# A change to a kernel

A Trainium2 kernel in raw Bass. Each change is traced through the code before it is run; then its result is given, and at the end why.

## The inputs

From the reference program:

~~~python
kernel_name = 'mk_prb_d1_jaxref_r8_15db8b'
_drawn_inputs = setup_inputs
def setup_inputs(seed: int=0):
    np.random.seed(seed)
    _w = jnp.asarray
    def _L0_attn_setup():
        import jax, jax.numpy as jnp
        import numpy as np
        B, S, D, H = (4, 256, 128, 16)
        DK = D // H
        def apply_rope(x, pos, inv_freq):
            sincos = pos[:, :, None].astype(jnp.float32) * inv_freq
            sin = jnp.repeat(jnp.sin(sincos), 2, axis=-1)[:, None]
            cos = jnp.repeat(jnp.cos(sincos), 2, axis=-1)[:, None]
            x_rot = jnp.stack([-x[..., 1::2], x[..., ::2]], axis=-1).reshape(x.shape)
            return x * cos + x_rot * sin
        key = jax.random.key(seed)
        ks = jax.random.split(key, 5)
        scale = 1.0 / np.sqrt(D)
        x = jax.random.normal(ks[0], (B, S, D), dtype=jnp.float32)
        W_q = jax.random.normal(ks[1], (D, D), dtype=jnp.float32) * scale
        W_k = jax.random.normal(ks[2], (D, D), dtype=jnp.float32) * scale
        W_v = jax.random.normal(ks[3], (D, D), dtype=jnp.float32) * scale
        W_o = jax.random.normal(ks[4], (D, D), dtype=jnp.float32) * scale
        return {'x': x, 'W_q': W_q, 'W_k': W_k, 'W_v': W_v, 'W_o': W_o}
    _L0_attn_in = _L0_attn_setup()
    def _L0_ffn_setup():
        import jax, jax.numpy as jnp
        import numpy as np
        E, K, D, F = (8, 2, 128, 512)
        EPS = 1e-06
        B, S = (2, 128)
        key = jax.random.key(seed)
        ks = jax.random.split(key, 6)
        s_in = 1.0 / np.sqrt(D)
        s_mid = 1.0 / np.sqrt(F)
        return {'x': jax.random.normal(ks[0], (B, S, D), dtype=jnp.float32), 'Wg': jax.random.normal(ks[1], (D, E), dtype=jnp.float32) * s_in, 'gamma': jnp.ones((E, D), dtype=jnp.float32), 'beta': jnp.zeros((E, D), dtype=jnp.float32), 'W1': jax.random.normal(ks[2], (E, D, F), dtype=jnp.float32) * s_in, 'b1': jnp.zeros((E, F), dtype=jnp.float32), 'W2': jax.random.normal(ks[3], (E, F, D), dtype=jnp.float32) * s_mid, 'b2': jnp.zeros((E, D), dtype=jnp.float32)}
    _L0_ffn_in = _L0_ffn_setup()
    _d = {'L0_attn_x': _L0_attn_in['x'], 'L0_attn_W_q': _L0_attn_in['W_q'], 'L0_attn_W_k': _L0_attn_in['W_k'], 'L0_attn_W_v': _L0_attn_in['W_v'], 'L0_attn_W_o': _L0_attn_in['W_o'], 'L0_ffn_Wg': _L0_ffn_in['Wg'], 'L0_ffn_gamma': _L0_ffn_in['gamma'], 'L0_ffn_beta': _L0_ffn_in['beta'], 'L0_ffn_W1': _L0_ffn_in['W1'], 'L0_ffn_b1': _L0_ffn_in['b1'], 'L0_ffn_W2': _L0_ffn_in['W2'], 'L0_ffn_b2': _L0_ffn_in['b2']}
    _x0 = _d['L0_attn_x']
    _d['L0_attn_x'] = jax.random.normal(jax.random.fold_in(jax.random.key(seed), 1), (4, 1024, 128), dtype=_x0.dtype)
    del _x0
    return _d
def setup_inputs(seed=0):
    import zlib
    import numpy as np
    out = dict(_drawn_inputs(seed))
    spreads = {'L0_ffn_gamma': (1.0, 0.2),
     'L0_ffn_beta': (0.0, 0.316),
     'L0_ffn_b1': (0.0, 0.319),
     'L0_ffn_b2': (0.0, 0.1)}
    factors = {}
    for name, (base, spread) in spreads.items():
        noise = np.random.default_rng([zlib.crc32(name.encode()), seed]).standard_normal(out[name].shape)
        drawn = base * np.exp(spread * noise) if base else spread * noise
        out[name] = jnp.asarray(drawn.astype(out[name].dtype))
    for name, factor in factors.items():
        out[name] = (out[name] * factor).astype(out[name].dtype)
    return out
~~~

## The kernel

This version passes the check below. Parts that the changes do not touch are left out, as marked.

~~~python
import math
from contextlib import ExitStack
import numpy as np
import concourse.bass as bass
from concourse import mybir
F32 = mybir.dt.float32
F32R = mybir.dt.float32r
BF16 = mybir.dt.bfloat16
I32 = mybir.dt.int32
U32 = mybir.dt.uint32
ALU = mybir.AluOpType
ACT = mybir.ActivationFunctionType
AX = mybir.AxisListType
P = 128
B, S, D = 4, 1024, 128
H, DK = 16, 8
E, F = 8, 512
T = B * S // P
TB = S // P
CH = 512
KB = S // P
FC = F // P
VW = DK + 1
QUADS = H // 4 * B
PER_QUAD = 2 * KB
PER_BATCH = 4 * PER_QUAD
STEPS = B * PER_BATCH
UNITS = 4
COPIES = 4
HIGH_BITS = -4096
ROPE_ORDER = ((0, 0), (0, 1), (1, 1), (1, 0))
SLOT_TILES = 72
TILE_BUFFERS = 4
SCATTER_LAG = TILE_BUFFERS + 2
NAME_FROM = 5
FIRST_ROW = 2 * TB * NAME_FROM
GROUP = 8
GROUPS = 2 * T // GROUP
W_LEN = F + F + FC + 2 + D
W2_AT, B1_AT, GA_AT, BE_AT, B2_AT = F, 2 * F, 2 * F + FC, 2 * F + FC + 1, 2 * F + FC + 2
LATE_E = 4
SCALE = 1.0 / math.sqrt(DK)
SAFE = 60.0
SWAPPED = [i ^ 1 for i in range(32)]
WO_AT, COLUMNS_AT = 3, 5
TURN_AT = {6: (1, 0), 7: (1, 1), 9: (2, 0), 11: (2, 1), 13: (3, 0), 15: (3, 1)}
VALUES_AT = {7 + k: (1 + k // 4, k % 4) for k in range(4 * (B - 1))}
TOP_AT = {4: 0, 11: 1, 15: 2, 19: 3}
XH_AT = 18
ROUTE_AT, RANKS_AT, PLACE_AT, SLOTS_AT = 20, 21, 23, 24
MARK_AT = {27 + 2 * g: g for g in range(GROUPS)}
INVERT_AT = {30 + 2 * g: g for g in range(GROUPS)}
TOKENS_AT = 46
PLAIN_AT = {46 + 2 * r: (1, r) for r in range(4)}
PLAIN_AT.update({PER_BATCH * b + 37 + 4 * r: (b + 1, r) for b in range(1, B - 1) for r in range(4)})
SPLIT_AT = {n + 1: piece for n, piece in PLAIN_AT.items()}
SQUARE_AT = {n + 3: piece for n, piece in PLAIN_AT.items()}
PROJECT_AT = {PER_BATCH * (b + 1) + 3 + 2 * h: (b, h) for b in range(B - 1) for h in range(2)}
PROJECT_AT[STEPS - 4] = (B - 1, 0)
FFN_FROM, DENSE_TILES = 54, 0
FREE_STEPS = [n for n in range(FFN_FROM, STEPS) if n not in PLAIN_AT and n not in PROJECT_AT]
FIRST, SECOND, WEIGHTS_AT = {}, {}, {}
used = 0
for t in range(SLOT_TILES):
    FIRST[FREE_STEPS[used]] = t
    used += t < SLOT_TILES - DENSE_TILES
    SECOND[FREE_STEPS[used]] = t - 1
    WEIGHTS_AT[FREE_STEPS[used]] = t + 2
    used += 1
SECOND[FREE_STEPS[used]] = SLOT_TILES - 1
SECOND = {n: t for n, t in SECOND.items() if t >= 0}
WEIGHTS_AT = {n: t for n, t in WEIGHTS_AT.items() if t < SLOT_TILES}
LEAVES_BANK = [n for n in SECOND if n not in FIRST and n % KB]
NORM_AT = {min(n for n in LEAVES_BANK if n >= max(m for m in SQUARE_AT if SQUARE_AT[m][0] == b) + 1): b
           for b in range(1, B)}
FLAG_AT = {min(m for m in LEAVES_BANK if m >= n + 2): b for n, b in NORM_AT.items()}
BRANCH_AT = 61
LOAD_AT = max(SECOND) + 2
MERGE_AT = {LOAD_AT + 8 + 5 * b: b for b in range(B)}
def bank_uses():
    count, use = [0, 0], {}
    def take(k, *piece):
        count[k] += 1
        use[piece] = count[k]
    take(0, "turn", 0, 0)
    take(1, "turn", 0, 1)
    take(0, "norm", 0)
    take(0, "bound", 0)
    for n in range(STEPS):
        if n == WO_AT:
            take(0, "wo")
        if n == COLUMNS_AT:
            take(1, "rows")
        if n in TURN_AT:
            take(0, "turn", *TURN_AT[n])
        if n in VALUES_AT:
            take(1, "values", *VALUES_AT[n])
        if n == RANKS_AT:
            take(1, "ranks")
        if n == min(INVERT_AT):
            take(1, "tokens")
        if n in PLAIN_AT:
            take(0, "plain", *PLAIN_AT[n])
        if n in NORM_AT:
            take(0, "norm", NORM_AT[n])
        if n in FLAG_AT:
            take(0, "bound", FLAG_AT[n])
        if n in PROJECT_AT:
            take(0, "out", *PROJECT_AT[n])
        if n == FFN_FROM - 1:
            take(1, "tile", 0)
        if n in FIRST:
            if FIRST[n] + 1 < SLOT_TILES:
                take(1, "tile", FIRST[n] + 1)
            take(0, "one", FIRST[n])
        if n in SECOND:
            take(1, "two", SECOND[n])
    take(0, "out", B - 1, 1)
    return use
USE = bank_uses()
def build(nc, x_d, wq_d, wk_d, wv_d, wo_d, wg_d, gamma_d, beta_d, w1_d, b1_d, w2_d, b2_d, cos_d, sin_d, const_d,
          out_d):
    ctx = ExitStack()
    with ctx:
        def sb(name, shape, dt=F32):
            return ctx.enter_context(nc.sbuf_tensor(name, shape, dt))
        def sem(name):
            return ctx.enter_context(nc.semaphore(name))
        xh_d = nc.dram_tensor("normed", [T * P, D], F32, kind="Internal").ap()
        y_d = nc.dram_tensor("token_out", [FIRST_ROW + 2 * T * P, D], F32, kind="Internal").ap()
        x = sb("x", [P, T, D])
        xn = sb("xn", [P, T, D])
        xnT = sb("xnT", [P, T * P])
        v9 = sb("v9", [P, B, KB, H, VW])
        ring = sb("ring", [P, UNITS, 2, CH])
        hl = sb("hl", [P, 2, 2, S])
        stack = [[sb(f"{s}{k}", [P, S]) for s in ("qs", "ks")] for k in range(2)]
        w_all = sb("w_all", [P, E, W_LEN])
# ... lines 139 to 142 left out
        place_mark = [marks[:, k * GROUP * P:(k + 1) * GROUP * P].rearrange("p (i c) -> p i c", i=GROUP)
                      for k in range(2)]
        tile_mark = marks[:, 2 * GROUP * P:2 * GROUP * P + GROUP * SLOT_TILES].rearrange("p (i c) -> p i c", i=GROUP)
        named_at = 3 * GROUP * P
        named = [marks[:, named_at + k * 2 * GROUP * SLOT_TILES:named_at + (k + 1) * 2 * GROUP * SLOT_TILES]
                 .rearrange("p (i v c) -> p i v c", i=GROUP, v=2) for k in range(2)]
        w_tile = [xn_flat[:, k * W_LEN:(k + 1) * W_LEN] for k in range(3)]
        work = sb("work", [P, 18 * P])
        xt = [work[:, k * P:(k + 1) * P] for k in range(TILE_BUFFERS)]
        ys = [work[:, (TILE_BUFFERS + k) * P:(TILE_BUFFERS + k + 1) * P] for k in range(TILE_BUFFERS)]
        xsT = [work[:, k * P:(k + 1) * P] for k in (8, 9)]
        hT = [work[:, (10 + FC * k) * P:(10 + FC * (k + 1)) * P].rearrange("p (c n) -> p c n", c=FC) for k in range(2)]
        cnt = work[:, 0:4 * T * E].rearrange("p (a t e) -> p a t e", a=4, e=E)
        pick = work[:, 4 * T * E:6 * T * E].rearrange("p (a t e) -> p a t e", a=2, e=E)
# ... lines 157 to 161 left out
        ident, before = const[:, 0:P], const[:, P:2 * P]
# ... lines 163 to 204 left out
        flag_f = sb("flag_f", [1, B + 1])
# ... lines 206 to 209 left out
        sc = [ctx.enter_context(nc.psum_tensor(f"sc{k}", [P, 2 * CH], F32)) for k in range(2)]
        acc = [ctx.enter_context(nc.psum_tensor(f"acc{k}", [P, CH], F32)) for k in range(2)]
        bank = [ctx.enter_context(nc.psum_tensor(f"bank{k}", [P, CH], F32)) for k in range(2)]
# ... lines 213 to 223 left out
        bank_full = [sem(f"bank_full{k}") for k in range(2)]
        bank_taken = [sem(f"bank_taken{k}") for k in range(2)]
# ... lines 226 to 232 left out
        base_ok, w_ok, merged, out_ok = (sem(n) for n in ("base_ok", "w_ok", "merged", "out_ok"))
        y_home = [sem(f"y_home{b}") for b in range(B)]
        xt_in = [sem(f"xt_in{k}") for k in range(TILE_BUFFERS)]
        y_out = [sem(f"y_out{k}") for k in range(TILE_BUFFERS)]
# ... lines 237 to 239 left out
        def wait(eng, s, value):
            if value > 0:
                eng.wait_ge(s, value)
        def body_steps(b):
            return range(PER_BATCH * b - 1, PER_BATCH * (b + 1) - 1)
        @block.sync
        def _(sp):
# ... lines 247 to 253 left out
            def load_stack(q, cols, landed):
                g = q % 4
                for s in range(2):
                    for c in range(COPIES):
                        part = c // 2 if s == 0 else c % 2
                        sp.dma_start(stack[q % 2][s][c:P:COPIES, cols], hl[32 * g:32 * g + 32, s, part, cols]
                                     ).then_inc(landed, 16)
            sp.wait_ge(low_ok, 2)
            load_stack(0, slice(0, CH), first_in)
            sp.wait_ge(low_ok, 4)
            load_stack(0, slice(CH, S), stack_in[0])
            load_stack(1, slice(0, S), stack_in[1])
            sp.dma_start(rows[0:32, :], b1_d.rearrange("e (c p) -> (e c) p", p=P)).then_inc(rows_in, 16)
            sp.dma_start(rows[32:40, :], gamma_d).then_inc(rows_in, 16)
            sp.dma_start(rows[40:48, :], beta_d).then_inc(rows_in, 16)
            for e in range(E):
                sp.dma_start(w_all[:, e, 0:F], w1_d[e]).then_inc(exp_in, 16)
                sp.dma_start(w_all[:, e, W2_AT:W2_AT + F].rearrange("p (c d) -> p c d", c=FC),
                             w2_d[e].rearrange("(c p) d -> p c d", p=P)).then_inc(exp_in, 16)
                sp.dma_start(w_all[:, e, B2_AT:B2_AT + D], b2_d[e:e + 1, :].to_broadcast([P, D])).then_inc(exp_in, 16)
            def load_outputs():
                sp.wait_ge(w_ok, SLOT_TILES)
                for k in range(TILE_BUFFERS):
                    sp.wait_ge(y_out[k], 16 * SLOT_TILES // TILE_BUFFERS)
                for b in range(B):
                    at = FIRST_ROW + 2 * S * b
                    sp.dma_start(y_in[b], y_d[at:at + 2 * S, :].rearrange("(p c) d -> p (c d)", p=P)
                                 ).then_inc(y_home[b], 16)
            def store_max(q):
                b = q // 4
                sp.wait_ge(m_split[b], q % 4 + 1)
                for j in range(4):
                    for i in range(2):
                        sp.dma_start(shift[32 * j + i:32 * j + i + 1, :].rearrange("o (q c) -> o q c", c=P),
                                     mrow[TB * j:TB * (j + 1), 1 + i, :]).then_inc(m_in[b], 16)
            for b in range(B):
                sp.wait_ge(flag_ok, b + 1)
                fast = sp.value_load(flag[0:1, b:b + 1], min_val=0, max_val=1)
                for n in body_steps(b):
                    q, step = (n + 1) // PER_QUAD, (n + 1) % PER_QUAD
                    if step == 0:
                        with sp.If(fast == 0):
                            store_max(q)
                    if step == (2 if (q + 1) % 4 else 8) and 1 <= q < QUADS - 1:
                        sp.wait_ge(low_ok, 4 * ((q + 1) // 4 + 1))
                        sp.wait_ge(s_mm, 2 * PER_QUAD * q)
                        load_stack(q + 1, slice(0, S), stack_in[(q + 1) % 2])
                    if n == XH_AT:
                        for later in range(B):
                            sp.wait_ge(xh_ok, TB * (later + 1))
                            sp.dma_start(xh_d[S * later:S * (later + 1), :].rearrange("(t p) d -> p t d", p=P),
                                         xn[:, TB * later:TB * (later + 1), :]).then_inc(xh_out, 16)
                    if n == LOAD_AT:
                        load_outputs()
            for b in range(B):
                sp.wait_ge(merged, b + 1)
                for h in range(2):
                    t = TB * b + 4 * h
                    sp.wait_ge(bank_taken[0], USE["out", b, h])
                    sp.dma_start(out_d[b].rearrange("(p t) d -> p t d", t=TB)[:, 4 * h:4 * h + 4, :],
                                 x[:, t:t + 4, :]).then_inc(out_ok, 16)
            sp.wait_ge(out_ok, 16 * 2 * B)
        @block.gpsimd
        def _(pool):
# ... lines 318 to 333 left out
            for t in range(T):
                if t % 4 == 0:
                    b, h = t // TB, t // 4 % 2
                    pool.wait_ge(bank_taken[1 if t == 4 else 0], USE["turn", b, h])
                nc.gpsimd.tensor_scalar(xn[:, t, :], xn[:, t, :], small[:, 7, t:t + 1], None, ALU.mult
                                        ).then_inc(xh_ok, 1)
# ... lines 340 to 343 left out
            for t in range(SLOT_TILES + SCATTER_LAG):
                if t < SLOT_TILES:
                    if t >= TILE_BUFFERS:
                        pool.wait_ge(bank_taken[1], USE["tile", t - TILE_BUFFERS])
                    pool.indirect_dma_start(out=xt[t % TILE_BUFFERS], out_offset=None, in_=xh_d[:, :],
                                            in_offset=bass.IndirectOffsetOnAxis(ap=token[:, 0, t:t + 1], axis=0)
                                            ).then_inc(xt_in[t % TILE_BUFFERS], 16)
                if TILE_BUFFERS <= t < TILE_BUFFERS + T // 4:
                    for base in range(4 * (t - TILE_BUFFERS), 4 * (t - TILE_BUFFERS) + 4):
                        nc.gpsimd.tensor_scalar(x[:, base, :], x[:, base, :], small[:, 13, base:base + 1],
                                                small[:, 14, base:base + 1], ALU.mult, ALU.add).then_inc(base_ok, 1)
                if t >= SCATTER_LAG:
                    done = t - SCATTER_LAG
                    pool.wait_ge(bank_taken[1], USE["two", done])
                    pool.indirect_dma_start(out=y_d[:, :], in_=ys[done % TILE_BUFFERS], in_offset=None,
                                            out_offset=bass.IndirectOffsetOnAxis(ap=token[:, 1, done:done + 1], axis=0)
                                            ).then_inc(y_out[done % TILE_BUFFERS], 16)
        @block.tensor
        def _(pe):
            def enter_bank(k, *piece):
                wait(pe, bank_taken[k], USE[piece] - 1)
            pe.wait_ge(const_in, 16)
            pe.wait_ge(wqk_in, 32)
# ... lines 367 to 371 left out
            def turn(b, h):
                if b == 0:
                    pe.wait_ge((xn_dve, xn_act)[h], 4)
                else:
                    pe.wait_ge(xn_pool, TB * (b - 1) + 4 * (h + 1))
                k = h if b == 0 else 0
                enter_bank(k, "turn", b, h)
                for u in range(4):
                    last = nc.tensor.transpose(bank[k][:, u * P:(u + 1) * P], xn[:, TB * b + 4 * h + u, :], ident)
                last.then_inc(bank_full[k], 1)
            def xnT_is_there(b, h):
                pe.wait_ge(bank_taken[1 if (b, h) == (0, 1) else 0], USE["turn", b, h])
            def values_of(dst, b, m):
                for u in range(2):
                    t = TB * b + 2 * m + u
                    last = nc.tensor.matmul(dst[:, u * (D + E):(u + 1) * (D + E)], xnT[:, t * P:(t + 1) * P],
                                            wvg[:, :], start=True, stop=True)
                return last
            def values(b, m):
                xnT_is_there(b, m // 2)
                enter_bank(1, "values", b, m)
                values_of(bank[1], b, m).then_inc(bank_full[1], 1)
            def project_qk(dst, b, c, k):
                return nc.tensor.matmul(dst, wT[:, k, :], xnT[:, b * S + c * CH:b * S + (c + 1) * CH], start=True,
                                        stop=True)
            def plain(b, r):
                c, s = ROPE_ORDER[r]
                enter_bank(0, "plain", b, r)
                project_qk(bank[0][:, :], b, c, 2 * s).then_inc(bank_full[0], 1)
            def head_norms(b):
                enter_bank(0, "norm", b)
                pe.wait_ge(sq_ok, 4 * b + 4)
                for r in range(4):
                    c, s = ROPE_ORDER[r]
                    j = 32 * (2 * s + c)
                    last = nc.tensor.matmul(bank[0][j:j + 32, :], head_of[:, :], square[b][r], start=True, stop=True)
                last.then_inc(bank_full[0], 1)
            def check_bound(b):
                enter_bank(0, "bound", b)
                nc.tensor.transpose(bank[0][0:1, 0:P], norms[:, :], ident).then_inc(bank_full[0], 1)
            turn(0, 0)
            turn(0, 1)
# ... lines 414 to 464 left out
            def weigh(n):
                qh, kb = n // KB, n % KB
                b, g = qh // 8, qh // 2 % 4
                if kb == 0:
                    wait(pe, acc_out, qh - 1)
                pe.wait_ge(e_ok, 2 * n + 2)
                for j in range(4):
                    last = nc.tensor.matmul(acc[qh % 2][32 * j:32 * j + VW, :], v9[:, b, kb, 4 * g + j, :],
                                            ring[:, (2 * n + j // 2) % UNITS, j % 2, :],
                                            start=(kb == 0), stop=(kb == KB - 1))
                last.then_inc(pv_mm, 1)
            def turn_wo():
                pe.wait_ge(wo_sorted, 1)
                enter_bank(0, "wo")
                nc.tensor.transpose(bank[0][:, 0:D], wo_by_head[:, :], ident).then_inc(bank_full[0], 1)
            def turn_rows():
                pe.wait_ge(rows_in, 48)
                enter_bank(1, "rows")
                nc.tensor.transpose(bank[1][:, 0:48], rows[0:48, :], ident[0:48, 0:48]).then_inc(bank_full[1], 1)
            def ranks():
                pe.wait_ge(pick_ok, 1)
                enter_bank(1, "ranks")
                nc.tensor.matmul(bank[1][:, 0:T * E], before, cnt[:, 0, :, :], start=True, stop=True)
                nc.tensor.matmul(bank[1][:, T * E:2 * T * E], ones[:, :], cnt[:, 0, :, :], start=True, stop=True
                                 ).then_inc(bank_full[1], 1)
            def invert(g):
                pe.wait_ge(mark_ok, g + 1)
                if g == 0:
                    enter_bank(1, "tokens")
                for i in range(GROUP):
                    last = nc.tensor.matmul(bank[1][:, 0:2 * SLOT_TILES], place_mark[g % 2][:, i, :],
                                            named[g % 2][:, i, :, :].rearrange("p v c -> p (v c)"),
                                            start=(g == 0 and i == 0), stop=(g == GROUPS - 1 and i == GROUP - 1))
                last.then_inc(mark_mm if g < GROUPS - 1 else bank_full[1], 1)
            def tile_in(t):
                pe.wait_ge(xt_in[t % TILE_BUFFERS], 16 * (t // TILE_BUFFERS + 1))
                enter_bank(1, "tile", t)
                nc.tensor.transpose(bank[1][:, 0:P], xt[t % TILE_BUFFERS], ident).then_inc(bank_full[1], 1)
            def layer_one(t):
                pe.wait_ge(w_ok, t + 1)
                pe.wait_ge(bank_taken[1], USE["tile", t])
                enter_bank(0, "one", t)
                for c in range(FC):
                    last = nc.tensor.matmul(bank[0][:, c * P:(c + 1) * P], w_tile[t % 3][:, c * P:(c + 1) * P],
                                            xsT[t % 2], start=True, stop=True)
                last.then_inc(bank_full[0], 1)
            def layer_two(t):
                pe.wait_ge(bank_taken[0], USE["one", t])
                enter_bank(1, "two", t)
                for c in range(FC):
                    last = nc.tensor.matmul(bank[1][:, 0:D], hT[t % 2][:, c, :],
                                            w_tile[t % 3][:, W2_AT + c * D:W2_AT + (c + 1) * D],
                                            start=(c == 0), stop=(c == FC - 1))
                last.then_inc(bank_full[1], 1)
            def project_out(b, h):
                pe.wait_ge(oT_ok, 2 * b + h + 1)
                enter_bank(0, "out", b, h)
                for i in range(4):
                    last = nc.tensor.matmul(bank[0][:, i * D:(i + 1) * D],
                                            oT[:, h * CH + i * P:h * CH + (i + 1) * P], woT[:, :], start=True,
                                            stop=True)
                last.then_inc(bank_full[0], 1)
            def aside(n):
                if n == WO_AT:
                    turn_wo()
                if n == COLUMNS_AT:
                    turn_rows()
                if n in TURN_AT:
                    turn(*TURN_AT[n])
                if n in VALUES_AT:
                    values(*VALUES_AT[n])
                if n == RANKS_AT:
                    ranks()
                if n in INVERT_AT:
                    invert(INVERT_AT[n])
                if n in PLAIN_AT:
                    plain(*PLAIN_AT[n])
                if n in PROJECT_AT:
                    project_out(*PROJECT_AT[n])
                if n == FFN_FROM - 1:
                    tile_in(0)
                if n in FIRST:
                    if FIRST[n] + 1 < SLOT_TILES:
                        tile_in(FIRST[n] + 1)
                    layer_one(FIRST[n])
                if n in SECOND:
                    layer_two(SECOND[n])
                if n in NORM_AT:
                    head_norms(NORM_AT[n])
                if n in FLAG_AT:
                    check_bound(FLAG_AT[n])
            def attend(b, slow):
                following = None
                for n in body_steps(b):
                    q = (n + 1) // PER_QUAD
                    if n + 1 == 0:
                        pe.wait_ge(first_in, 16 * 2 * COPIES)
                        if slow:
                            pe.wait_ge(stack_in[0], 16 * 2 * COPIES)
                    elif n + 1 == 4:
                        pe.wait_ge(stack_in[0], 16 * 2 * COPIES)
                    elif (n + 1) % PER_QUAD == 0:
                        pe.wait_ge(stack_in[q % 2], 16 * 2 * COPIES * (q // 2 + 1))
                    if slow and (n + 1) % PER_QUAD == 0:
                        maxima(q)
                    for u in range(2):
                        wait(pe, e_ok, 2 * n + u + 1)
                        scores(n + 1, u, slow)
# ... lines 573 to 576 left out
                    if n >= 0:
                        if n % PER_BATCH == 0 and n > 0:
                            pe.wait_ge(v_ok, 4 * (n // PER_BATCH))
                        weigh(n)
                        aside(n)
                    if not slow and n == PER_BATCH * b + BRANCH_AT and b + 1 < B:
                        following = flag_of(b + 1)
                return following
            def flag_of(b):
                pe.wait_ge(flag_ok, b + 1)
                return pe.value_load(flag[0:1, b:b + 1], min_val=0, max_val=1)
            def batches(b, fast):
                with pe.If(fast == 1):
                    following = attend(b, False)
                    if b + 1 < B:
                        batches(b + 1, following)
                with pe.Else():
                    for later in range(b, B):
                        attend(later, True)
# ... lines 596 to 599 left out
        def _(act):
# ... lines 601 to 609 left out
            for s in range(2):
                nc.scalar.copy(wT[:, 2 * s, :], ps[:, s, :]).then_inc(wT_ok, 1)
                two = ps[:, s, :].rearrange("p (i r) -> p i r", r=2)
                rot = wT[:, 2 * s + 1, :].rearrange("p (i r) -> p i r", r=2)
                nc.scalar.copy(rot[:, :, 0], two[:, :, 1]).then_inc(wT_ok, 1)
                nc.scalar.copy(rot[:, :, 1], two[:, :, 0]).then_inc(wT_ok, 1)
            act.wait_ge(wv_tr, 1)
            nc.scalar.copy(wvg[:, 0:D], acc[1][:, 0:D]).then_inc(wvg_ok, 1)
            act.wait_ge(ln_ok, 1)
            for t in range(4, TB):
                nc.scalar.activation(xn[:, t, :], x[:, t, :], ACT.Identity, scale=small[:, 6, t:t + 1],
                                     bias=small[:, 8, t:t + 1]).then_inc(xn_act, 1)
            act.wait_ge(bank_full[1], USE["turn", 0, 1])
            nc.scalar.copy(xnT[:, CH:2 * CH], bank[1][:, :]).then_inc(bank_taken[1], 1)
            for r in range(4):
                act.wait_ge(proj, r + 1)
# ... lines 626 to 633 left out
            for n in range(STEPS):
                for u in range(2):
                    act.wait_ge(s_mm, 2 * n + u + 1)
                    nc.scalar.activation(ring[:, (2 * n + u) % UNITS, :, :],
                                         sc[u][:, :].rearrange("p (h c) -> p h c", h=2),
                                         ACT.Exp, scale=SCALE).then_inc(e_ok, 1)
                if n in SQUARE_AT:
                    b, r = SQUARE_AT[n]
# ... lines 642 to 647 left out
        def _(v):
            chain = [0]
            def link(ins):
                chain[0] += 1
                ins.then_inc(dve, 1)
                v.wait_ge(dve, chain[0])
            def bank_is_full(k, *piece):
                v.wait_ge(bank_full[k], USE[piece])
            nc.vector.memset(ones[:, :], 1.0).then_inc(ones_ok, 1)
            v.wait_ge(const_in, 16)
            nc.vector.tensor_copy(head_of[:, :], head_row).then_inc(head_ok, 1)
            def rsqrt(src, dst, ts, done=None):
# ... lines 660 to 665 left out
                for k in range(3):
# ... lines 667 to 669 left out
                    if k == 2 and done is not None:
                        last.then_inc(done, 1)
                    else:
                        link(last)
            def moments(b):
                v.wait_ge(x_in[b], 16)
                for t in range(TB * b, TB * (b + 1)):
                    last = nc.vector.bn_stats(stats[:, t, :], x[:, t, :])
                link(last)
                for t in range(TB * b, TB * (b + 1)):
                    last = nc.vector.bn_aggr(mv[:, t, :], stats[:, t, :])
                link(last)
            def factors(ts):
                link(nc.vector.tensor_scalar(small[:, 9, ts], mv[:, ts, 1], 1e-5, None, ALU.add))
                rsqrt(9, 6, ts)
                nc.vector.scalar_tensor_tensor(out=small[:, 8, ts], in0=mv[:, ts, 0], scalar=-1.0,
                                               in1=small[:, 6, ts], op0=ALU.mult, op1=ALU.mult).then_inc(ln_ok, 1)
            def split_high(r):
                c, s = ROPE_ORDER[r]
                at = slice(c * CH, (c + 1) * CH)
                return nc.vector.tensor_scalar(hl[:, s, 0, at].bitcast(I32), turned[r % 2][:, :].bitcast(I32),
                                               HIGH_BITS, None, ALU.bitwise_and)
            def bound(b):
                bank_is_full(0, "norm", b)
                nc.vector.reduce_max(norms[:, :], bank[0][:, :], AX.X).then_inc(bank_taken[0], 1)
            def decide(b):
                bank_is_full(0, "bound", b)
                of_rows = bank[0][0:1, 0:P].rearrange("o (s c h) -> o s c h", s=2, c=2)
                for k in range(2):
                    last = nc.vector.reduce_max(norm_b[:, k, :], of_rows[:, k, :, 0:H].rearrange("o c h -> o h c"), AX.X)
                last.then_inc(bank_taken[0], 1)
                v.wait_ge(bank_taken[0], USE["bound", b])
                link(nc.vector.tensor_tensor(norm_b[:, 2, :], norm_b[:, 0, :], norm_b[:, 1, :], ALU.mult))
                link(nc.vector.reduce_max(flag_f[:, B:B + 1], norm_b[:, 2, :], AX.X))
                if b == 0:
                    link(nc.vector.tensor_scalar(flag_f[:, 0:1], flag_f[:, B:B + 1], (SAFE / SCALE) ** 2, None,
                                                 ALU.is_le))
                else:
                    link(nc.vector.scalar_tensor_tensor(out=flag_f[:, b:b + 1], in0=flag_f[:, B:B + 1],
                                                        scalar=(0.0 if b == 1 else (SAFE / SCALE) ** 2), in1=flag_f[:, b - 1:b],
                                                        op0=ALU.is_le, op1=ALU.mult))
                nc.vector.tensor_copy(flag[:, b:b + 1], flag_f[:, b:b + 1]).then_inc(flag_ok, 1)
            moments(0)
            factors(slice(0, TB))
            v.wait_ge(ln_ok, 1)
            for t in range(4):
                nc.vector.tensor_scalar(xn[:, t, :], x[:, t, :], small[:, 6, t:t + 1], small[:, 8, t:t + 1],
                                        ALU.mult, ALU.add).then_inc(xn_dve, 1)
            bank_is_full(0, "turn", 0, 0)
            nc.vector.tensor_copy(xnT[:, 0:CH], bank[0][:, :]).then_inc(bank_taken[0], 1)
            v.wait_ge(rope_in, 32)
            for r in range(4):
                c, s = ROPE_ORDER[r]
                at = slice(c * CH, (c + 1) * CH)
                v.wait_ge(proj, r + 1)
                wait(v, low_ok, r - 1)
                nc.vector.tensor_tensor(rotated[:, :], sc[r % 2][:, CH:2 * CH], sin[:, at], ALU.mult)
                v.wait_ge(sq_ok, r + 1)
                nc.vector.tensor_tensor(turned[r % 2][:, :], sc[r % 2][:, 0:CH], cos[:, at], ALU.mult
                                        ).then_inc(rope_out, 1)
                v.wait_ge(rope_out, r + 1)
# ... lines 731 to 762 left out
            def tail(qh):
                g, half = qh // 2 % 4, qh % 2
                v.wait_ge(pv_mm, KB * (qh + 1))
                nc.vector.transpose(blocks[:, :, :].rearrange("p q r -> p (q r)"), acc[qh % 2][:, :]
                                    ).then_inc(acc_out, 1)
                v.wait_ge(acc_out, qh + 1)
                link(nc.vector.reciprocal(rec[:, :], blocks[:, :, DK]))
                link(nc.vector.tensor_tensor(att[:, half, :, DK * g:DK * (g + 1)], blocks[:, :, 0:DK],
                                             rec[:, :].unsqueeze(2).to_broadcast([P, H, DK]), ALU.mult))
                if g == 3:
                    nc.vector.transpose(oT[:, half * CH:(half + 1) * CH],
                                        att[:, half, :, :].rearrange("p q r -> p (q r)")).then_inc(oT_ok, 1)
            def take_wo():
                bank_is_full(0, "wo")
                nc.vector.tensor_copy(woT[:, :], bank[0][:, 0:D]).then_inc(bank_taken[0], 1)
            def take_rows():
                bank_is_full(1, "rows")
                nc.vector.tensor_copy(w_all[:, :, B1_AT:B1_AT + FC],
                                      bank[1][:, 0:32].rearrange("p (e c) -> p e c", e=E))
                nc.vector.tensor_copy(w_all[:, :, GA_AT], bank[1][:, 32:40])
                nc.vector.tensor_copy(w_all[:, :, BE_AT], bank[1][:, 40:48]).then_inc(bank_taken[1], 1)
            def take_turned(b, h):
                bank_is_full(0, "turn", b, h)
                at = b * S + h * CH
                nc.vector.tensor_copy(xnT[:, at:at + CH], bank[0][:, :]).then_inc(bank_taken[0], 1)
            def take_values(b, m):
                t = TB * b + 2 * m
                bank_is_full(1, "values", b, m)
                src = bank[1][:, 0:2 * (D + E)].rearrange("p (t c) -> p t c", t=2)
                nc.vector.tensor_copy(v9[:, b, 2 * m:2 * m + 2, :, 0:DK],
                                      src[:, :, 0:D].rearrange("p t (h d) -> p t h d", h=H)).then_inc(v_ok, 1)
                nc.vector.tensor_copy(score[:, t:t + 2, :], src[:, :, D:D + E]).then_inc(bank_taken[1], 1)
            def tops(b):
                if b > 0:
                    v.wait_ge(bank_taken[1], USE["values", b, 3])
                for t in range(TB * b, TB * (b + 1)):
                    last = nc.vector.max(top[:, t, :], score[:, t, :])
                link(last)
                for t in range(TB * b, TB * (b + 1)):
                    last = nc.vector.max_index(topi[:, t, :], top[:, t, :], score[:, t, :])
                link(last)
            def route():
                nc.vector.tensor_tensor(small[:, 0, :], top[:, :, 1], top[:, :, 0], ALU.subtract).then_inc(gap_ok, 1)
                link(nc.vector.tensor_copy(topf[:, :, :], topi[:, :, 0:2]))
                for k in range(2):
                    link(nc.vector.tensor_tensor(pick[:, k, :, :], iota_e.unsqueeze(1).to_broadcast([P, T, E]),
                                                 topf[:, :, k:k + 1].to_broadcast([P, T, E]), ALU.is_equal))
                nc.vector.tensor_tensor(cnt[:, 0, :, :], pick[:, 0, :, :], pick[:, 1, :, :], ALU.add
                                        ).then_inc(pick_ok, 1)
            def take_ranks():
                bank_is_full(1, "ranks")
                nc.vector.tensor_copy(rank[:, :, :, :], bank[1][:, :].rearrange("p (a t e) -> p a t e", a=2, e=E)
                                      ).then_inc(bank_taken[1], 1)
            def gates():
                v.wait_ge(gate_exp, 1)
                e, w1, w2, ws = small[:, 1, :], small[:, 2, :], small[:, 3, :], small[:, 4, :]
                link(nc.vector.tensor_scalar(w2, e, 1.0, None, ALU.add))
                link(nc.vector.reciprocal(w1, w2))
                link(nc.vector.tensor_tensor(w2, e, w1, ALU.mult))
                link(nc.vector.tensor_tensor(ws, w1, w2, ALU.add))
                link(nc.vector.tensor_tensor(small[:, 11, :], ws, small[:, 6, :], ALU.mult))
                nc.vector.tensor_tensor(small[:, 14, :], ws, small[:, 8, :], ALU.mult)
                nc.vector.tensor_scalar(small[:, 13, :], small[:, 11, :], 1.0, None, ALU.add).then_inc(ws_ok, 1)
            def place():
                v.wait_ge(bank_taken[1], USE["ranks",])
                link(nc.vector.tensor_copy(cnt[:, 1, :, :], rank[:, 1, :, :]))
                a, far = 1, 1
# ... lines 830 to 867 left out
            def halves_of_slots():
                v.wait_ge(slot_ok, 2)
                both = slot[:, :, :].rearrange("p k t -> p (k t)").bitcast(I32)
                nc.vector.tensor_scalar(slot_i[:, 0, :], both, 7, None, ALU.arith_shift_right)
                link(nc.vector.tensor_scalar(slot_i[:, 1, :], both, P - 1, None, ALU.bitwise_and))
                link(nc.vector.tensor_copy(slot_hl[:, :, :], slot_i[:, :, :]))
# ... lines 874 to 888 left out
            def tokens():
                bank_is_full(1, "tokens")
                nc.vector.tensor_copy(names[:, :, :], bank[1][:, 0:2 * SLOT_TILES].rearrange("p (v c) -> p v c", v=2)
                                      ).then_inc(bank_taken[1], 1)
                v.wait_ge(bank_taken[1], USE["tokens",])
                row, pair = names[:, 0, :], names[:, 1, :]
                nc.vector.scalar_tensor_tensor(out=unused[:, 0, :], in0=row, scalar=0.0, in1=iota_t[:, 0:SLOT_TILES],
# ... lines 896 to 909 left out
            def take_plain(b, r):
                c = ROPE_ORDER[r][0]
                at = slice(c * CH, (c + 1) * CH)
                bank_is_full(0, "plain", b, r)
                nc.vector.tensor_tensor(turned[r % 2][:, :], bank[0][:, :], cos[:, at], ALU.mult)
                nc.vector.stream_shuffle(rotated[:, :], bank[0][:, :], SWAPPED).then_inc(bank_taken[0], 1)
            def split(b, r):
                c, s = ROPE_ORDER[r]
                at = slice(c * CH, (c + 1) * CH)
                v.wait_ge(bank_taken[0], USE["plain", b, r])
                link(nc.vector.tensor_tensor(rotated[:, :], rotated[:, :], sin[:, at], ALU.mult))
                nc.vector.tensor_tensor(turned[r % 2][:, :], turned[r % 2][:, :], rotated[:, :], ALU.add
# ... lines 922 to 928 left out
            def add_out(b, h):
                t = TB * b + 4 * h
                bank_is_full(0, "out", b, h)
                v.wait_ge(base_ok, t + 4)
                nc.vector.tensor_tensor(x[:, t:t + 4, :], bank[0][:, :].rearrange("p (t d) -> p t d", t=4),
                                        x[:, t:t + 4, :], ALU.add).then_inc(bank_taken[0], 1)
            def weights(t):
                e = v.value_load(owner[0:1, t:t + 1], min_val=0, max_val=E - 1)
                if t >= 3:
                    v.wait_ge(bank_taken[1], USE["two", t - 3])
                nc.vector.tensor_copy(w_tile[t % 3], w_all[:, bass.ds(e, 1), :].rearrange("p o w -> p (o w)")
                                      ).then_inc(w_ok, 1)
            def columns(t):
                bank_is_full(1, "tile", t)
                v.wait_ge(w_ok, t + 1)
                nc.vector.tensor_scalar(xsT[t % 2], bank[1][:, 0:P], w_tile[t % 3][:, GA_AT:GA_AT + 1],
                                        w_tile[t % 3][:, BE_AT:BE_AT + 1], ALU.mult, ALU.add
                                        ).then_inc(bank_taken[1], 1)
            def relu(t):
                bank_is_full(0, "one", t)
                for c in range(FC):
                    last = nc.vector.tensor_scalar(hT[t % 2][:, c, :], bank[0][:, c * P:(c + 1) * P],
                                                   w_tile[t % 3][:, B1_AT + c:B1_AT + c + 1], 0.0, ALU.add, ALU.max)
                last.then_inc(bank_taken[0], 1)
            def rows_out(t):
                bank_is_full(1, "two", t)
                wait(v, y_out[t % TILE_BUFFERS], 16 * (t // TILE_BUFFERS))
                nc.vector.tensor_tensor(ys[t % TILE_BUFFERS], bank[1][:, 0:D], w_tile[t % 3][:, B2_AT:B2_AT + D], ALU.add
                                        ).then_inc(bank_taken[1], 1)
            def merge(b):
                v.wait_ge(y_home[b], 16)
# ... lines 960 to 970 left out
            def aside(n):
                if n % KB == 0 and n > 0:
                    tail(n // KB - 1)
                if n == WO_AT:
# ... lines 975 to 986 left out
                    take_ranks()
                if n == PLACE_AT:
                    gates()
                if n == SLOTS_AT:
                    place()
                    halves_of_slots()
                if n in MARK_AT:
                    mark(MARK_AT[n])
                if n == TOKENS_AT:
                    tokens()
                if n in PLAIN_AT:
                    take_plain(*PLAIN_AT[n])
                if n in PROJECT_AT:
                    add_out(*PROJECT_AT[n])
                if n == FFN_FROM - 1:
                    v.wait_ge(exp_in, 16 * 3 * E)
                    v.wait_ge(owner_ok, 1)
                    weights(0)
                    columns(0)
                    weights(1)
                if n in FIRST:
                    if FIRST[n] + 1 < SLOT_TILES:
                        columns(FIRST[n] + 1)
                    relu(FIRST[n])
                if n in SECOND:
                    rows_out(SECOND[n])
                if n in WEIGHTS_AT:
                    weights(WEIGHTS_AT[n])
                if n in SPLIT_AT:
                    split(*SPLIT_AT[n])
                if n in NORM_AT:
                    bound(NORM_AT[n])
                if n in FLAG_AT:
                    decide(FLAG_AT[n])
                if n in MERGE_AT:
                    merge(MERGE_AT[n])
            for b in range(B):
                v.wait_ge(flag_ok, b + 1)
                fast = v.value_load(flag[0:1, b:b + 1], min_val=0, max_val=1)
                for n in body_steps(b):
                    if (n + 1) % PER_QUAD == 0:
                        with v.If(fast == 0):
                            maxima((n + 1) // PER_QUAD)
                    if n >= 0:
                        aside(n)
            tail(2 * QUADS - 1)
            add_out(B - 1, 1)
def positions():
    return np.arange(S).reshape(P, TB).T.reshape(S)
def rope_tables():
    inv_freq = (np.float32(1.0) / np.power(np.float32(10000.0), np.arange(0, DK, 2, dtype=np.float32)
                                           / np.float32(DK))).astype(np.float32)
    angle = positions().astype(np.float32)[None, :] * np.tile(np.repeat(inv_freq, 2), H)[:, None]
    sign = np.where(np.arange(P) % 2 == 0, np.float32(-1.0), np.float32(1.0))[:, None]
    return np.cos(angle).astype(np.float32), sign * np.sin(angle).astype(np.float32)
def constants():
    c = np.zeros((P, 5 * P + 2 * T), np.float32)
    i = np.arange(P)
    c[:, 0:P] = np.eye(P)
    c[:, P:2 * P] = i[:, None] < i[None, :]
    c[:, 2 * P:2 * P + H] = (i[:, None] // DK) == np.arange(H)[None, :]
    c[:, 3 * P:3 * P + E] = np.arange(E)
    c[:, 3 * P + E:3 * P + E + SLOT_TILES + 2] = np.arange(SLOT_TILES + 2)
    c[:, 4 * P - 1] = i + NAME_FROM
    c[:, 4 * P:5 * P] = i[None, :]
    c[:, 5 * P:5 * P + 2 * T] = (2 * np.arange(T)[None, :] + np.arange(2)[:, None]).reshape(1, 2 * T)
    return c
INPUTS = ["L0_attn_x", "L0_attn_W_q", "L0_attn_W_k", "L0_attn_W_v", "L0_attn_W_o", "L0_ffn_Wg", "L0_ffn_gamma",
          "L0_ffn_beta", "L0_ffn_W1", "L0_ffn_b1", "L0_ffn_W2", "L0_ffn_b2"]
def kernel(**inputs):
# ... lines 1057 to 1063 left out
    for name, a in given:
        arrays[name] = a
        args.append(nc.dram_tensor(name, a.shape, mybir.dt.from_np(a.dtype), kind="ExternalInput").ap())
    args.append(nc.dram_tensor("out", (B, S, D), F32, kind="ExternalOutput").ap())
# ... lines 1068 to 1070 left out
~~~

## The check

Each version is built for the chip and then run in the instruction-level simulator with its race detector on. The run must end, and the outputs must be finite and agree with the reference within bounds. A version can fail by a data race, a semaphore race, a deadlock, NaN or inf, wrong values, a read of memory that it has not written, or a refusal by the build. The simulator fills memory that was never written with NaN and refuses most reads of bytes that still belong to an earlier tile.

## Change 1, to the kernel above

~~~diff
--- before.py
+++ after.py
@@ -29,7 +29,7 @@
 COPIES = 4
 HIGH_BITS = -4096
 ROPE_ORDER = ((0, 0), (0, 1), (1, 1), (1, 0))
-SLOT_TILES = 72
+SLOT_TILES = 71
 TILE_BUFFERS = 4
 SCATTER_LAG = TILE_BUFFERS + 2
 NAME_FROM = 5
@@ -57,26 +57,31 @@
 SQUARE_AT = {n + 3: piece for n, piece in PLAIN_AT.items()}
 PROJECT_AT = {PER_BATCH * (b + 1) + 3 + 2 * h: (b, h) for b in range(B - 1) for h in range(2)}
 PROJECT_AT[STEPS - 4] = (B - 1, 0)
-FFN_FROM, DENSE_TILES = 54, 0
+LONG_UNTIL, LONG_IN = 68, range(35, 60)
+FFN_FROM = 54
 FREE_STEPS = [n for n in range(FFN_FROM, STEPS) if n not in PLAIN_AT and n not in PROJECT_AT]
+TWO_STEPS = (((0, FC), None), (None, (0, FC)))
+THREE_STEPS = (((0, 3), None), ((3, FC), (0, 2)), (None, (2, FC)))
 FIRST, SECOND, WEIGHTS_AT = {}, {}, {}
 used = 0
 for t in range(SLOT_TILES):
-    FIRST[FREE_STEPS[used]] = t
-    used += t < SLOT_TILES - DENSE_TILES
-    SECOND[FREE_STEPS[used]] = t - 1
-    WEIGHTS_AT[FREE_STEPS[used]] = t + 2
-    used += 1
-SECOND[FREE_STEPS[used]] = SLOT_TILES - 1
-SECOND = {n: t for n, t in SECOND.items() if t >= 0}
-WEIGHTS_AT = {n: t for n, t in WEIGHTS_AT.items() if t < SLOT_TILES}
+    wide = FREE_STEPS[used] < LONG_UNTIL or FREE_STEPS[used] % PER_BATCH in LONG_IN
+    for one, two in THREE_STEPS if wide else TWO_STEPS:
+        if one:
+            FIRST[FREE_STEPS[used]] = (t, *one)
+        if two and t > 0:
+            SECOND[FREE_STEPS[used]] = (t - 1, *two)
+        used += 1
+    if t + 2 < SLOT_TILES:
+        WEIGHTS_AT[FREE_STEPS[used - 1]] = t + 2
+SECOND[FREE_STEPS[used]] = (SLOT_TILES - 1, 0, FC)
 LEAVES_BANK = [n for n in SECOND if n not in FIRST and n % KB]
 NORM_AT = {min(n for n in LEAVES_BANK if n >= max(m for m in SQUARE_AT if SQUARE_AT[m][0] == b) + 1): b
            for b in range(1, B)}
 FLAG_AT = {min(m for m in LEAVES_BANK if m >= n + 2): b for n, b in NORM_AT.items()}
 BRANCH_AT = 61
 LOAD_AT = max(SECOND) + 2
-MERGE_AT = {LOAD_AT + 8 + 5 * b: b for b in range(B)}
+MERGE_AT = {LOAD_AT + 4 + 3 * b: b for b in range(B)}
 def bank_uses():
     count, use = [0, 0], {}
     def take(k, *piece):
@@ -110,11 +115,15 @@
         if n == FFN_FROM - 1:
             take(1, "tile", 0)
         if n in FIRST:
-            if FIRST[n] + 1 < SLOT_TILES:
-                take(1, "tile", FIRST[n] + 1)
-            take(0, "one", FIRST[n])
+            t, c0, c1 = FIRST[n]
+            if c0 == 0:
+                if t + 1 < SLOT_TILES:
+                    take(1, "tile", t + 1)
+                take(0, "one", t)
         if n in SECOND:
-            take(1, "two", SECOND[n])
+            t, c0, c1 = SECOND[n]
+            if c0 == 0:
+                take(1, "two", t)
     take(0, "out", B - 1, 1)
     return use
 USE = bank_uses()
@@ -274,7 +283,7 @@
             def load_outputs():
                 sp.wait_ge(w_ok, SLOT_TILES)
                 for k in range(TILE_BUFFERS):
-                    sp.wait_ge(y_out[k], 16 * SLOT_TILES // TILE_BUFFERS)
+                    sp.wait_ge(y_out[k], 16 * len(range(k, SLOT_TILES, TILE_BUFFERS)))
                 for b in range(B):
                     at = FIRST_ROW + 2 * S * b
                     sp.dma_start(y_in[b], y_d[at:at + 2 * S, :].rearrange("(p c) d -> p (c d)", p=P)
@@ -500,22 +509,26 @@
                 pe.wait_ge(xt_in[t % TILE_BUFFERS], 16 * (t // TILE_BUFFERS + 1))
                 enter_bank(1, "tile", t)
                 nc.tensor.transpose(bank[1][:, 0:P], xt[t % TILE_BUFFERS], ident).then_inc(bank_full[1], 1)
-            def layer_one(t):
-                pe.wait_ge(w_ok, t + 1)
-                pe.wait_ge(bank_taken[1], USE["tile", t])
-                enter_bank(0, "one", t)
-                for c in range(FC):
+            def layer_one(t, c0, c1):
+                if c0 == 0:
+                    pe.wait_ge(w_ok, t + 1)
+                    pe.wait_ge(bank_taken[1], USE["tile", t])
+                    enter_bank(0, "one", t)
+                for c in range(c0, c1):
                     last = nc.tensor.matmul(bank[0][:, c * P:(c + 1) * P], w_tile[t % 3][:, c * P:(c + 1) * P],
                                             xsT[t % 2], start=True, stop=True)
-                last.then_inc(bank_full[0], 1)
-            def layer_two(t):
-                pe.wait_ge(bank_taken[0], USE["one", t])
-                enter_bank(1, "two", t)
-                for c in range(FC):
+                if c1 == FC:
+                    last.then_inc(bank_full[0], 1)
+            def layer_two(t, c0, c1):
+                if c0 == 0:
+                    pe.wait_ge(bank_taken[0], USE["one", t])
+                    enter_bank(1, "two", t)
+                for c in range(c0, c1):
                     last = nc.tensor.matmul(bank[1][:, 0:D], hT[t % 2][:, c, :],
                                             w_tile[t % 3][:, W2_AT + c * D:W2_AT + (c + 1) * D],
                                             start=(c == 0), stop=(c == FC - 1))
-                last.then_inc(bank_full[1], 1)
+                if c1 == FC:
+                    last.then_inc(bank_full[1], 1)
             def project_out(b, h):
                 pe.wait_ge(oT_ok, 2 * b + h + 1)
                 enter_bank(0, "out", b, h)
@@ -544,11 +557,12 @@
                 if n == FFN_FROM - 1:
                     tile_in(0)
                 if n in FIRST:
-                    if FIRST[n] + 1 < SLOT_TILES:
-                        tile_in(FIRST[n] + 1)
-                    layer_one(FIRST[n])
+                    t, c0, c1 = FIRST[n]
+                    if c0 == 0 and t + 1 < SLOT_TILES:
+                        tile_in(t + 1)
+                    layer_one(t, c0, c1)
                 if n in SECOND:
-                    layer_two(SECOND[n])
+                    layer_two(*SECOND[n])
                 if n in NORM_AT:
                     head_norms(NORM_AT[n])
                 if n in FLAG_AT:
@@ -706,7 +720,7 @@
                                                  ALU.is_le))
                 else:
                     link(nc.vector.scalar_tensor_tensor(out=flag_f[:, b:b + 1], in0=flag_f[:, B:B + 1],
-                                                        scalar=(0.0 if b == 1 else (SAFE / SCALE) ** 2), in1=flag_f[:, b - 1:b],
+                                                        scalar=(0.0 if b == 3 else (SAFE / SCALE) ** 2), in1=flag_f[:, b - 1:b],
                                                         op0=ALU.is_le, op1=ALU.mult))
                 nc.vector.tensor_copy(flag[:, b:b + 1], flag_f[:, b:b + 1]).then_inc(flag_ok, 1)
             moments(0)
@@ -1005,11 +1019,15 @@
                     columns(0)
                     weights(1)
                 if n in FIRST:
-                    if FIRST[n] + 1 < SLOT_TILES:
-                        columns(FIRST[n] + 1)
-                    relu(FIRST[n])
+                    t, c0, c1 = FIRST[n]
+                    if c0 == 0 and t + 1 < SLOT_TILES:
+                        columns(t + 1)
+                    if c1 == FC:
+                        relu(t)
                 if n in SECOND:
-                    rows_out(SECOND[n])
+                    t, c0, c1 = SECOND[n]
+                    if c1 == FC:
+                        rows_out(t)
                 if n in WEIGHTS_AT:
                     weights(WEIGHTS_AT[n])
                 if n in SPLIT_AT:
~~~

### Trace

1. The diff in order.
- `SLOT_TILES` goes from 72 to 71: widths of `tile_mark`, `named`, `names` and `token`, and the tile loops.
- The schedule now has `LONG_UNTIL`, `LONG_IN`, `TWO_STEPS` and `THREE_STEPS`. `FIRST` and `SECOND` hold `(t, c0, c1)`, and a tile takes two or three free steps.
- `MERGE_AT` becomes `LOAD_AT + 4 + 3 * b`.
- `bank_uses` takes a bank only where `c0 == 0`.
- `load_outputs` counts `y_out[k]` per buffer.
- `layer_one` and `layer_two` wait at `c0 == 0` and increment `bank_full` at `c1 == FC`.
- PE `aside` passes the ranges.
- `decide` forces flag 0 at `b == 3` instead of `b == 1`.
- Vector `aside` runs `columns` at `c0 == 0`, and `relu` and `rows_out` at `c1 == FC`.

2. Does 71 hold every routed token? There are 2·32·128 = 8192 slots, or 64 full tiles. Rounding up eight experts adds at most 7 tiles, so 71 is the exact worst case. `place`, `mark` and `tokens` are partly left out; the printed widths derive from `SLOT_TILES` and shrink. The inversion matmul writes 142 fp32 columns, inside a 512-column bank.

3. Is `16 * len(range(k, SLOT_TILES, TILE_BUFFERS))` right? Buffers 0, 1 and 2 serve 18 tiles each (last ones 68, 69, 70) and buffer 3 serves 17 (last one 67). The sum is 71, and each scatter adds 16 to `y_out[done % TILE_BUFFERS]`. The waits are 288, 288, 288 and 272, which the pool loop reaches.

4. The schedule by hand. KB = 8, PER_QUAD = 16, PER_BATCH = 64, STEPS = 256. `PLAIN_AT` holds 46, 48, 50, 52, then 101, 105, 109, 113, then 165, 169, 173, 177. `PROJECT_AT` holds 67, 69, 131, 133, 195, 197, 252. `FREE_STEPS` begins 54 to 66, then 68, then 70 onward.
- t0: 54, 55, 56. t1: 57, 58, 59. t2: 60, 61, 62. t3: 63, 64, 65.
- t4 starts at 66 < 68, so it is wide: 66, 68, 70.
- t5 to t18 take two steps each, from 71 to 98. t19 is 99, 100, 102.
- t20 to t25 are wide and end at 123. t26 to t44 are short and end at 163.
- t45 starts at 164 (164 % 64 = 36), so it is wide: 164, 166, 167.
- t70 starts at 227 and takes 227, 228, 229, and `SECOND[230] = (70, 0, FC)`.
`LOAD_AT` is 232 and the merges fall at 236, 239, 242 and 245, all inside the 256 steps. No index overruns.

5. Where do norm and flag land for batch 1? The largest `SQUARE_AT` step for b = 1 is 52 + 3 = 55, so the norm needs a step of at least 56 in `LEAVES_BANK`. Step 56 is the third of t0, and `if two and t > 0` leaves it out of `SECOND`. Step 57 is in `FIRST` only, and 58 is in both. Step 59 is `(None, (2, FC))` of t1, in `SECOND` only, with 59 % 8 = 3. So `NORM_AT[59] = 1`. The flag needs at least 61: 61 holds `FIRST` `(2, 3, FC)`, so it is excluded. Step 62 is in `SECOND` only and 62 % 8 = 6. So `FLAG_AT[62] = 1`.

6. Does `BRANCH_AT = 61` still follow the flag? In `attend(0, False)`, the PE at n = 61 runs `aside(61)` and then `following = flag_of(b + 1)`, which is `pe.wait_ge(flag_ok, 2)`. The second `flag_ok` comes only from `decide(1)`, which the vector `aside` reaches at n = 62. `decide(1)` begins with `bank_is_full(0, "bound", 1)`, and that increment comes from `check_bound(1)` on the PE, in its own `aside(62)`. That lies behind the PE's wait at 61. The PE waits for the vector engine, which waits for a later PE instruction: a cycle. In the passing schedule the two-step tiles gave `SECOND` at 57 and 59, so the norm was at 57 and the flag at 59, before 61.

7. Is that path taken? It needs batch 0 to be fast. `decide(0)` compares with the bound, without the forced 0.0. Its value depends on data and on the left-out start of the program, so fast is likely but not proven here. If batch 0 is slow, `not slow` skips the branch wait, and the run goes on to step 66.

8. Can another piece enter bank 0 between the halves of a split layer one? For t4, step 66 issues `layer_one(4, 0, 3)` without any increment of `bank_full[0]`. Step 67 is `project_out(0, 0)`, whose `enter_bank(0, "out", 0, 0)` waits for `bank_taken[0] >= USE["out", 0, 0] - 1`. `bank_uses` takes `("one", 4)` at 66 and `("out", 0, 0)` at 67, so the value is `USE["one", 4]`. That increment comes from `relu(4)`, run by the vector engine at 68 where `c1 == FC`. It waits for `bank_full[0]` from `layer_one(4, 3, 4)`, which the PE issues at 68, after its wait at 67. The vector engine at 67 is itself in `add_out(0, 0)`, waiting for a `bank_full[0]` that the PE has not reached. This second cycle lies on both the fast and the slow path.

9. Are there further splits? t45 has its halves at 164 and 166, with `plain(3, 0)` at 165 in bank 0: the same cycle. t19 has both layer-one halves at 99 and 100 and plain at 101, so its bank 0 is already handed over. `layer_two` of tile 18 spans 100 and 102 in bank 1, and plain does not use bank 1. That split closes.

10. Does a split layer two disturb its accumulation? It keeps `start=(c == 0)` and `stop=(c == FC - 1)`. At step 58 `layer_two(0, 0, 2)` opens bank 1 and step 59 ends it. The next bank 1 use, `tile_in(2)`, is at step 60, after the group. The PE's attention matmuls between them use `sc` and `acc`, separate tensors. By the PSUM rules of the Trainium skill, `first_mm` clears bits only in its own bank, so the partial sum survives.

11. Are buffers reused safely? `weights(t + 2)` overwrites `w_tile[(t + 2) % 3]`, last used by tile t − 1. It waits for `USE["two", t - 1]`, and `rows_out(t - 1)` stands before it in the same vector `aside`. At 59 `rows_out(0)` precedes `weights(3)`. `relu(1)` at 58 writes `hT[1]` while `layer_two(0)` reads `hT[0]`. No race was found here.

12. The `b == 3` change selects the slow path for batch 3. It is a real alternative path that computes the same output, so values are not the concern.

13. Weighing. Two wait cycles are fixed by program order. The one at step 61 is met first when batch 0 is fast. The one at step 67 is certain on either path, because the PE waits for the release of a bank whose own last matmul it has not yet issued. Both come well before any output is stored, and no printed line relieves them. The forecast is a deadlock.

Verdict before the run: it deadlocks (chance of passing: 2 in 100).

### Result

The version deadlocked.

~~~text
DeadlockException: Deadlock detected!
simulate(): machine quiescent with 18 timeline(s) still parked — deadlock:
  core 0 I-214: parked on SemWait { wait: SyncWait { sync_type: semaphore, id: 146, ant_name: Some("flag_ok"), wait_mode: sem_ge_imm, wait_value: Some(2), wait_reg: None }, receive_overhead_ns: 0 }
  core 0 I-2213: parked on SemWait { wait: SyncWait { sync_type: semaphore, id: 146, ant_name: Some("flag_ok"), wait_mode: sem_ge_imm, wait_value: Some(2), wait_reg: None }, receive_overhead_ns: 12 }
  core 0 I-23300: parked on SemWait { wait: SyncWait { sync_type: semaphore, id: 152, ant_name: Some("s_mm"), wait_mode: sem_ge_imm, wait_value: Some(127), wait_reg: None }, receive_overhead_ns: 8 }
[cut]
~~~

## Trying a fix

Step 6 found it: the two printed waits for `flag_ok` at 2 fit `flag_of(1)` and the sync engine; `s_mm` at 127 is activation step 63. The rest is cut. Derive `BRANCH_AT` from `FLAG_AT`, and shorten tiles that step 8's split would interrupt.

~~~diff
--- before.py
+++ after.py
@@ -66,5 +66,6 @@
 used = 0
 for t in range(SLOT_TILES):
-    wide = FREE_STEPS[used] < LONG_UNTIL or FREE_STEPS[used] % PER_BATCH in LONG_IN
+    wide = ((FREE_STEPS[used] < LONG_UNTIL or FREE_STEPS[used] % PER_BATCH in LONG_IN)
+            and FREE_STEPS[used + 1] == FREE_STEPS[used] + 1)
     for one, two in THREE_STEPS if wide else TWO_STEPS:
         if one:
@@ -80,5 +81,5 @@
            for b in range(1, B)}
 FLAG_AT = {min(m for m in LEAVES_BANK if m >= n + 2): b for n, b in NORM_AT.items()}
-BRANCH_AT = 61
+BRANCH_AT = max(n - PER_BATCH * (b - 1) for n, b in FLAG_AT.items())
 LOAD_AT = max(SECOND) + 2
 MERGE_AT = {LOAD_AT + 4 + 3 * b: b for b in range(B)}
~~~

Tiles 4, 20 and 46 become short, so no bank 0 piece falls inside a split layer one. The flags land at 62, 123 and 187, and `BRANCH_AT` becomes 62, the last step of each batch's loop, after `check_bound`. The last `SECOND` is 226 and the merges end at 241. Left-out aliases and the late slow batch remain risks, but the printed waits close, so a pass is likely. Chance of passing: 85 in 100.

The patched version passed the check.

The run confirms that both patched lines together end in a pass; no run tested either alone, so the second cycle rests on the code. The patched version was not run on a chip. It cures the fault without extra waits. The added condition makes tiles 4, 20 and 46 short; as the tiles after them move to other steps, tiles 19, 45 and 70 also lose the three-step form that they had in the failing version, and tiles 26 and 52 gain it. `BRANCH_AT` could still be checked against 62, since a larger value would match no step in `body_steps(b)`.

## Why change 1 failed

The rule comes from the code: a wait cannot be met by an instruction behind it in the same stream, nor by one on another engine that itself waits for such an instruction. Before the change, two-step tiles put `FLAG_AT` for batch 1 at 59, ahead of the fixed `BRANCH_AT`, and one step issued a whole layer one, so no `bank_full[0]` was left owing at a step boundary. A chip would hang too, since the printed waits alone close the cycle; the Trainium skill's page on debugging hangs names unsatisfiable semaphore waits as a cause.

The trace in hindsight. The forecast of a deadlock was right. Steps 5 and 6 decided it.

Step 10 is false in "`tile_in(2)`, is at step 60": `tile_in(2)` is issued at 57 with tile 1, and step 60 issues `tile_in(3)`. The group of steps 58 and 59 still closes first.

The result settles step 7: batch 0 took the fast path. Step 12's "computes the same output" rests on partly left-out `maxima` and `scores`.

The second fault, steps 8 and 9, follows from the code but was not reached. In the failing version tiles 46, 47 and 48 (168/170, 172/174, 176/178) share it, which step 9 does not list. The patched version lacks it, because its added condition keeps the two layer-one halves on adjacent steps.

To carry over. When a schedule table is re-spaced, recompute every step derived from it and compare it with fixed steps such as `BRANCH_AT`: whatever the awaited flag needs from the waiting engine must be issued there before the wait. Where one bank use is split over two steps, check that no other use of that bank falls between them.
